# Causal cross-attention followed by a product-key expert feed-forward layer, per batch

A Trainium2 kernel in raw Bass, and a series of changes to it. Each change is traced through the code, then its result is given.

The kernel pipelines the batches over passes `it`: `front` (attention, normalisation, key similarities), `pick` (top choices turned into one-hot matrices), `dense` (down-projection and gelu) and `tail` (output) each run one pass behind the one before. Every pass has `SLOTS` = 16 slots, and in each slot PE, ScalarE, VectorE and GpSimd issue their share in program order; three passes are peeled at the start, four at the end, and the rest form a `Fori` loop. In the dense part, pair `n` goes from `h_ps` through `gelu` to `w32`, which is split into `w_hi` and `w_lo` and multiplied with `up` into `acc`. Most rotating buffers have two or three slots, and counting semaphores such as `w_ready`, `w_hi_ready`, `w_lo_ready`, `up_done`, `copied` and `s_filled` order the engines. SP loads the inputs and stores `x1` once `out_ready` allows it.

## The inputs

The reference program's inputs, by name, type and shape:

~~~text
x: float32 [16, 256, 256]
ctx_1024: float32 [16, 256, 256]
L0_xattn_w_q: float32 [256, 256]
L0_xattn_w_k: float32 [256, 256]
L0_xattn_w_v: float32 [256, 256]
L0_ffn_w_q: float32 [2048, 256]
L0_ffn_keys: float32 [8, 64, 2, 128]
L0_ffn_expert_down: float32 [4096, 256]
L0_ffn_expert_up: float32 [4096, 256]
L0_ffn_norm_w: float32 [256]
~~~

## The kernel

This version passes the check below. Parts that the changes do not touch are left out, as marked.

~~~python
from contextlib import ExitStack
import concourse.bass as bass
from concourse import mybir
def cross_attention_and_expert_ffn(
    nc: bass.Bass,
    x: bass.AP,
    ctx: bass.AP,
    attn_wq: bass.AP,
    attn_wk: bass.AP,
    attn_wv: bass.AP,
    ffn_wq: bass.AP,
    ffn_keys: bass.AP,
    expert_down: bass.AP,
    expert_up: bass.AP,
    norm_w: bass.AP,
    out: bass.AP,
):
    F32, F16 = mybir.dt.float32, mybir.dt.float16
    U16, I32 = mybir.dt.uint16, mybir.dt.int32
    ALU = mybir.AluOpType
    ACT = mybir.ActivationFunctionType
    X = mybir.AxisListType.X
    P = 128
    NBATCH, NTOK, D = x.shape
    NT = NTOK // P
    ND = D // P
    NHEAD, NKEY, _, DK = ffn_keys.shape
    K = 8
    NPICK = NHEAD * K
    NEXP = NKEY * NKEY
    NE = NEXP // P
    NPAIR = NE // 2
    NSIM = 2 * NHEAD * NKEY
    BANK = 512
    GT = 16
    HG = GT // 2
    NG = P // GT
    SLOTS = NPAIR
    TURN_AT, S_AT = 4, 7
    UP_AT = 5
    HOT_AT = (4, 6, 7, 8, 9, 10, 11, 12)
    FILLS = 12
    NEG = -3.0e38
    assert NT == 2 and ND == 2 and NPICK * 2 == P and NKEY * 2 == P and SLOTS == 2 * NG
    Z_SCALE = 2.0**10
    FULL = 2.0**14
    PICK_SCALE = 2.0**13
    HEADROOM = 2.0**-11
    ONE_OVER = 2130706432.0
    EXPONENT = 0x7F800000
    C_NORM, C_FRONT, C_SEARCH, C_PICK, C_HOT, C_FINAL = 16, 23, 64, 54, 16, 4
    es = ExitStack()
    with es:
        def sb(name, shape, dt=F32):
            return es.enter_context(nc.sbuf_tensor(name, shape, dt))
        def sem(name):
            return es.enter_context(nc.semaphore(name))
        down_t = sb("down_t", [P, 2, ND, NEXP], F16)
        up = sb("up", [P, NE, 2, D], F16)
        keys_q = sb("keys_q", [P, 2, ND, NSIM], F16)
        wqk = sb("wqk", [P, ND, D])
        wv = sb("wv", [P, ND, D])
# ... lines 63 to 130 left out
        bank = [es.enter_context(nc.psum_tensor(f"bank{i}", [P, BANK], F32)) for i in range(8)]
# ... lines 132 to 185 left out
        s_filled = sem("s_filled")
        s_stored = sem("s_stored")
        dve_pick = sem("dve_pick")
        dve_hot = sem("dve_hot")
        h_filled = sem("h_filled")
        gelu_ready = sem("gelu_ready")
        w_ready = sem("w_ready")
        w_hi_ready = sem("w_hi_ready")
        w_lo_ready = sem("w_lo_ready")
        up_done = sem("up_done")
        dve_final = sem("dve_final")
        out_ready = sem("out_ready")
        out_stored = sem("out_stored")
        COPIES = ["ctx_t", "normed_t", "q_t", "v", "probs_t", "z_hi", "sim0", "sim1", "sim2", "sim3"]
        NCOPY = len(COPIES)
        def copy_no(b, name):
            return b * NCOPY + COPIES.index(name) + 1
        def after(eng, semaphore, count):
            if isinstance(count, int) and count <= 0:
                return
            eng.wait_ge(semaphore, count)
        def settle(eng):
            eng.sem_inc(settled, 1)
        class Steps:
            def __init__(self, eng, semaphore, start=0):
                self.eng, self.semaphore, self.start, self.n = eng, semaphore, start, 0
            def add(self, instruction):
                instruction.then_inc(self.semaphore, 1)
                self.n += 1
            def met(self):
                self.eng.wait_ge(self.semaphore, self.start + self.n)
            def link(self, instruction):
                self.add(instruction)
                self.met()
        STAGES = dict(front=(0, NBATCH), following=(0, NBATCH - 1), pick=(1, NBATCH + 1), dense=(2, NBATCH + 2),
                      tail=(3, NBATCH + 3))
        def passes(eng, body, extra=lambda it: None):
            def peeled(its):
                for it in its:
                    body(it, {s for s, (a, z) in STAGES.items() if a <= it < z})
                    extra(it)
            peeled(range(0, 3))
            with eng.Fori(3, NBATCH - 1) as it:
                body(it, set(STAGES))
            peeled(range(NBATCH - 1, NBATCH + 3))
        def lagged(stages, k, lag):
            return "dense" in stages if k >= lag else "tail" in stages
        def flat(t):
            return t.rearrange("p a d -> p (a d)")
        block = es.enter_context(nc.Block())
        @block.sync
        def _(sp):
            def weight(dst, src, semaphore):
                sp.dma_start(dst, src).then_inc(semaphore, 16)
            def halves(w):
                return w.rearrange("(a p) n -> p a n", p=P)
            weight(attn_in[:, 0], halves(attn_wq), attn_loaded)
            weight(attn_in[:, 1], halves(attn_wk), attn_loaded)
            sp.dma_start(x_in[:], x[0].rearrange("(t p) d -> p t d", p=P)).then_inc(x_loaded, 16)
            sp.dma_start(ctx_in[:], ctx[0].rearrange("(t p) d -> p t d", p=P)).then_inc(ctx_loaded, 16)
            weight(wv[:], halves(attn_wv), wv_loaded)
            kv = ffn_keys.rearrange("(g h) k s c -> (h k) s g c", h=2)
            for s in range(2):
                weight(keys_in[:, s], kv[:, s], keys_loaded)
            weight(ffn_wq_in, ffn_wq.rearrange("(g p) d -> p g d", p=P), keys_loaded)
            sp.dma_start(norm_col, norm_w.rearrange("(a p) -> p a", p=P),
                         allow_slow_non_contiguous=True).then_inc(keys_loaded, 16)
            weight(norm_row, norm_w.partition_broadcast(P), down_loaded)
            for w, src, semaphore in ((down_in, expert_down, down_loaded), (up_in, expert_up, up_loaded)):
                for a in range(2):
                    weight(w[a * NKEY : (a + 1) * NKEY],
                           src.rearrange("(i j2 jp) d -> jp i j2 d", j2=NE, jp=2)[a], semaphore)
            def load_x(b):
                after(sp, x1_ready, b)
                sp.dma_start(x_in[:], x[b].rearrange("(t p) d -> p t d", p=P)).then_inc(x_loaded, 16)
            def load_ctx(b):
                after(sp, front_filled, (b - 1) * FILLS + 4 if not isinstance(b, int) or b > 0 else 0)
                sp.dma_start(ctx_in[:], ctx[b].rearrange("(t p) d -> p t d", p=P)).then_inc(ctx_loaded, 16)
            def body(it, stages):
                if "tail" in stages:
                    sp.wait_ge(out_ready, it - 2)
                    sp.dma_start(
                        out[it - 3].rearrange("(t p) d -> p t d", p=P), x1[:, it % 3, :, :]
                    ).then_inc(out_stored, 16)
                if "front" in stages and not (isinstance(it, int) and it == NBATCH - 1):
                    load_ctx(it + 1)
                    load_x(it + 1)
            for it in range(0, 3):
                body(it, {"front"})
            with sp.Fori(3, NBATCH - 1) as it:
                body(it, {"front", "tail"})
            for it in range(NBATCH - 1, NBATCH + 3):
                body(it, {"tail"})
            sp.wait_ge(out_stored, 16 * NBATCH)
        @block.gpsimd
        def _(pool):
            st = Steps(pool, setup_pool)
            st.add(nc.gpsimd.memset(ident[:], 0.0))
            st.add(nc.gpsimd.memset(ident16[:], 0.0))
            st.add(nc.gpsimd.memset(causal[:], 0.0))
            st.add(nc.gpsimd.memset(hot_b[:].rearrange("p a b c t -> p (a b c t)"), 0.0))
            st.add(nc.gpsimd.iota(col[:], [[1, P], [0, GT]], base=0, channel_multiplier=0,
                                  allow_small_or_imprecise_dtypes=True))
            st.met()
            for m in (ident, ident16):
                st.add(nc.gpsimd.affine_select(out=m[:], in_=m[:], compare_op=ALU.not_equal, fill=1.0, base=0,
                                               pattern=[[-1, P]], channel_multiplier=1))
            for c in (0, 2 * P):
                st.add(nc.gpsimd.affine_select(out=causal[:, c : c + P], in_=causal[:, c : c + P],
                                               compare_op=ALU.is_ge, fill=NEG, base=0,
                                               pattern=[[-1, P]], channel_multiplier=1))
            st.met()
            nc.gpsimd.memset(newton[:], 0.0).then_inc(consts, 1)
            rmax = bass.bass_isa.ReduceOp.max
            pool.wait_ge(key_max_ready, 1)
            nc.gpsimd.partition_all_reduce(key_scale, key_max, P, rmax).then_inc(key_max_shared, 1)
            pool.wait_ge(down_loaded, 16 * 3)
            nc.gpsimd.tensor_tensor(down_in, down_in, norm_row.unsqueeze(1).to_broadcast([P, NE, D]),
                                    ALU.mult).then_inc(down_normed, 1)
            pool.wait_ge(experts_max_ready, 1)
            nc.gpsimd.partition_all_reduce(all_max, up_max, P, rmax).then_inc(experts_max_shared, 1)
            pool.wait_ge(scales_ready, 1)
            nc.gpsimd.tensor_tensor(up_in, up_in, up_scale.unsqueeze(1).to_broadcast([P, NE, D]),
                                    ALU.mult).then_inc(up_scaled, 1)
            for i in range(NG):
                tiles = slice(i * NE // NG, (i + 1) * NE // NG)
                pool.wait_ge(up_hi_ready, i + 1)
                nc.gpsimd.tensor_tensor(up[:, tiles, 1, :], up_in[:, tiles], up[:, tiles, 0, :],
                                        ALU.subtract).then_inc(up_lo_ready, 1)
            def body(it, stages):
                for k in range(SLOTS):
                    n = (it - 2) * NPAIR + k
                    if "dense" in stages:
                        if k == 0:
                            pool.wait_ge(s_stored, (it - 1) * NG)
                        pool.wait_ge(gelu_ready, n + 1)
                        after(pool, w_lo_ready, n - 1)
                        after(pool, w_hi_ready, n - 1)
                        nc.gpsimd.tensor_tensor(w32[:, k % 2], gelu[:], s_all[:, it % 2, 2 * k : 2 * k + 2, :],
                                                ALU.mult).then_inc(w_ready, 1)
                    if lagged(stages, k, 1):
                        pool.wait_ge(w_hi_ready, n)
                        after(pool, up_done, n - 2)
                        nc.gpsimd.tensor_tensor(w_lo[:, (k - 1) % 2], w32[:, (k - 1) % 2], w_hi[:, (k - 1) % 2],
                                                ALU.subtract).then_inc(w_lo_ready, 1)
            passes(pool, body)
        @block.scalar
        def _(act):
            act.wait_ge(attn_turned, 1)
            for w in range(2):
                nc.scalar.activation(flat(attn_t[:, w]), bank[w][:], ACT.Copy).then_inc(attn_t_ready, 1)
            act.wait_ge(wqk_made, 1)
            nc.scalar.activation(flat(wqk[:]), bank[2][:], ACT.Copy, scale=float(D) ** -0.5).then_inc(wqk_ready, 1)
            act.wait_ge(keys_turned, 1)
            for s in range(2):
                nc.scalar.activation(keys_t[:, s], bank[4 + s][:], ACT.Copy).then_inc(keys_t_ready, 1)
            def copy(dst, src, **kw):
                nc.scalar.activation(dst, src, ACT.Copy, **kw).then_inc(copied, 1)
            def body(it, stages):
                for k in range(SLOTS):
                    n = (it - 2) * NPAIR + k
                    if "dense" in stages:
                        act.wait_ge(h_filled, n + 1)
                        after(act, w_ready, n)
                        for e in range(2):
                            g = nc.scalar.activation(gelu[:, e, :], h_ps[k % 2][:, e * NTOK : (e + 1) * NTOK],
                                                     ACT.Gelu, scale=gelu_scale[:, 2 * k + e : 2 * k + e + 1])
                        g.then_inc(gelu_ready, 1)
                    if lagged(stages, k, 1):
                        act.wait_ge(w_ready, n)
                        after(act, up_done, n - 2)
                        nc.scalar.activation(w_hi[:, (k - 1) % 2], w32[:, (k - 1) % 2], ACT.Copy).then_inc(w_hi_ready, 1)
                    if "pick" in stages:
                        b = it - 1
                        if S_AT <= k < S_AT + NG:
                            g = k - S_AT
                            if g == 0:
                                after(act, w_ready, (b - 1) * NPAIR)
                            act.wait_ge(s_filled, b * NG + g + 1)
                            tiles = s_all[:, (it + 1) % 2].rearrange("p j (t n) -> p t j n", t=NT)
                            for half in range(2):
                                at = g * GT + half * HG
                                s = nc.scalar.activation(
                                    tiles[:, :, :, at : at + HG],
                                    s_ps[half][:].rearrange("p (t j n) -> p t j n", t=NT, n=HG), ACT.Copy,
                                    scale=s_scale[:, 0:1])
                            s.then_inc(s_stored, 1)
                    if "front" in stages:
                        b = it
                        def filled(i):
                            act.wait_ge(front_filled, b * FILLS + i + 1)
                        if k == 0:
                            filled(0)
# ... lines 379 to 384 left out
                        if k == 3:
                            act.wait_ge(scores_masked, b + 1)
                            for t, cols in ((0, slice(0, P)), (1, slice(P, 3 * P))):
                                nc.scalar.activation(probs[:, cols], probs[:, cols], ACT.Exp, bias=neg_max[:, t : t + 1],
                                                     accum_out=row_sum[:, t : t + 1]).then_inc(probs_ready, 1)
                        if k == 4:
                            filled(4)
                            copy(flat(v[:]), f_ps[1][:])
                            filled(5)
                            copy(probs_t, f_ps[0][:, 0 : 3 * P])
                        if k == 7:
                            filled(7)
                            after(act, h_filled, (it - 2) * NPAIR)
                            copy(flat(z16[:, it % 3, 0]), f_ps[1][:])
                        if 8 <= k < 12:
                            i = k - 8
                            filled(8 + i)
                            after(act, sims_used, (b - 1) * NT + i // 2 + 1 if not isinstance(b, int) or b > 0 else 0)
                            copy(sims[:, i // 2, (i % 2) * BANK : (i % 2 + 1) * BANK], f_ps[i % 2][:])
                    if isinstance(it, int) and it == 1 and UP_AT <= k < UP_AT + NG:
                        i = k - UP_AT
                        tiles = slice(i * NE // NG, (i + 1) * NE // NG)
                        act.wait_ge(up_scaled, 1)
                        nc.scalar.activation(up[:, tiles, 0, :], up_in[:, tiles], ACT.Copy).then_inc(up_hi_ready, 1)
                    if "pick" in stages:
                        b = it - 1
                        if k == TURN_AT:
                            act.wait_ge(picks_turned, b + 1)
                            after(act, hot_ready, b * NG * NT)
                            nc.scalar.activation(picks_t[:].rearrange("p q t -> p (q t)"),
                                                 s_ps[0][:].bitcast(F16)[:, 0 : 4 * P], ACT.Copy).then_inc(picks_t_ready, 1)
            def experts(it):
                if it != 0:
                    return
                act.wait_ge(row_scale_ready, 1)
                for q in range(NE // 4 + 1):
                    if q < NE // 4:
                        for j in range(4 * q, 4 * q + 4):
                            nc.scalar.activation(down_in[:, j, :], down_in[:, j, :], ACT.Copy,
                                                 scale=row_max[:, j : j + 1]).then_inc(down_scaled, 1)
                    if q > 0:
                        for a in range(ND):
                            g = (q - 1) * ND + a
                            act.wait_ge(down_turned, g + 1)
                            nc.scalar.activation(down_t[:, 0, a, (q - 1) * BANK : q * BANK], bank[g % 4][:],
                                                 ACT.Copy).then_inc(down_hi_ready, 1)
            passes(act, body, experts)
        @block.vector
        def _(dve):
            st = Steps(dve, setup_dve)
            def ts(o, i, s1, s2, op0, op1=None):
                return nc.vector.tensor_scalar(o, i, s1, s2, op0, op1) if op1 is not None else nc.vector.tensor_scalar(
                    o, i, s1, s2, op0)
            def power_of_two(o, i, steps):
                steps.link(ts(o.bitcast(I32), i.bitcast(I32), EXPONENT, None, ALU.bitwise_and))
            def inverse(o, i, steps):
                steps.link(ts(o.bitcast(I32), i.bitcast(I32), -1.0, ONE_OVER, ALU.mult, ALU.add))
            def keys():
# ... lines 443 to 449 left out
                nc.vector.tensor_reduce(key_max, flat(keys_raw), X, ALU.max,
                                        apply_absolute_value=True).then_inc(key_max_ready, 1)
                dve.wait_ge(key_max_shared, 1)
                st.link(ts(key_scale, key_scale, 1e-30, None, ALU.max))
# ... lines 454 to 456 left out
                st.link(nc.vector.tensor_copy(keys_q[:, 0], keys_raw))
                nc.vector.tensor_tensor(keys_q[:, 1], keys_raw, keys_q[:, 0], ALU.subtract).then_inc(keys_q_ready, 1)
            def down_scales():
                dve.wait_ge(down_normed, 1)
                st.link(nc.vector.tensor_reduce(row_max, down_in, X, ALU.max, apply_absolute_value=True))
                st.add(nc.vector.tensor_reduce(up_max[:, 0:1], row_max, X, ALU.max))
                st.link(ts(row_max, row_max, 1e-30, None, ALU.max))
                power_of_two(row_scale, row_max, st)
                st.add(ts(gelu_scale[:], row_scale, 1.0 / (FULL * Z_SCALE), None, ALU.mult))
                inverse(row_max, row_scale, st)
                st.link(ts(row_max, row_max, FULL, None, ALU.mult))
                dve.sem_inc(row_scale_ready, 1)
            def up_largest():
                dve.wait_ge(up_loaded, 16 * 2)
                st.link(nc.vector.tensor_reduce(up_max[:, 1:2], flat(up_in), X, ALU.max, apply_absolute_value=True))
                dve.sem_inc(experts_max_ready, 1)
            def experts(it):
                if it != 0:
                    return
                dve.wait_ge(experts_max_shared, 1)
                st.link(ts(all_max, all_max, 1e-30, None, ALU.max))
                power_of_two(all_max, all_max, st)
                inverse(up_scale, all_max[:, 1:2], st)
                st.link(ts(up_scale, up_scale, FULL, None, ALU.mult))
                dve.sem_inc(scales_ready, 1)
                st.link(ts(up_exp, all_max[:, 1:2], 1.0 / FULL, None, ALU.mult))
                inverse(s_scale[:], all_max[:, 0:1], st)
                st.link(ts(s_scale[:], s_scale[:], HEADROOM, None, ALU.mult))
                st.link(ts(out_scale[:], all_max[:, 0:1], up_exp, 1.0 / (PICK_SCALE * HEADROOM), ALU.mult, ALU.mult))
                st.link(ts(out_scale[:], out_scale[:], key_exp, 1.0 / (FULL * Z_SCALE), ALU.mult, ALU.mult))
                for g in range(NE * ND // 4):
                    a, q = g % ND, g // ND
                    cols = slice(q * BANK, (q + 1) * BANK)
                    dve.wait_ge(down_hi_ready, g + 1)
                    nc.vector.tensor_tensor(down_t[:, 1, a, cols], bank[g % 4][:], down_t[:, 0, a, cols],
                                            ALU.subtract).then_inc(down_lo_ready, 1)
            def normalise(src, steps, factor, eps, scale, ready):
                for t in range(NT):
                    steps.add(nc.vector.bn_stats(stats[:, t, :], src(t)))
                steps.met()
                settle(dve)
                for t in range(NT):
                    steps.add(nc.vector.bn_aggr(mean_var[:, t, :], stats[:, t, :]))
                steps.met()
                steps.link(ts(var[:], mean_var[:, :, 1], factor, eps, ALU.mult, ALU.add))
                steps.link(ts(rstd[:].bitcast(I32), var[:].bitcast(I32), 1, None, ALU.logical_shift_right))
                steps.link(ts(rstd[:].bitcast(I32), rstd[:].bitcast(I32), -1.0, float(0x5F3759DF), ALU.mult, ALU.add))
                for _ in range(3):
                    steps.link(nc.vector.tensor_tensor(newton[:], rstd[:], rstd[:], ALU.mult))
                    steps.link(nc.vector.scalar_tensor_tensor(newton[:], newton[:], -0.5, var[:], ALU.mult, ALU.mult))
                    steps.link(nc.vector.scalar_tensor_tensor(rstd[:], newton[:], 1.5, rstd[:], ALU.add, ALU.mult))
                if scale != 1.0:
                    steps.link(ts(rstd[:], rstd[:], scale, None, ALU.mult))
                for t in range(NT):
                    last = ts(normed[:, t, :], src(t), mean_var[:, t, 0:1], rstd[:, t : t + 1], ALU.subtract, ALU.mult)
                    last.then_inc(ready, 1)
            def layernorm_x(b):
                steps = Steps(dve, dve_norm, b * C_NORM)
                dve.wait_ge(x_loaded, 16 * (b + 1))
                after(dve, front_filled, (b - 1) * FILLS + 8 if not isinstance(b, int) or b > 0 else 0)
                normalise(lambda t: x_in[:, t, :], steps, 1.0, 1e-5, 1.0, normed_ready)
                assert steps.n == C_NORM, steps.n
            def search(t, at, b):
                steps = Steps(dve, dve_search, b * C_SEARCH + (2 * t + at) * 2 * NHEAD)
                if not at:
                    dve.wait_ge(copied, copy_no(b, "sim1" if t == 0 else "sim3"))
                    if t == 0:
                        after(dve, picks_ready, b)
                else:
                    steps.met()
                settle(dve)
                for s in range(2):
                    for h in range(NHEAD):
                        c = (s * NHEAD + h) * NKEY
                        if at:
                            steps.add(nc.vector.max_index(top_at[:, s, t, h, :], top[:, s, t, h, :], sims[:, t, c : c + NKEY]))
                        else:
                            steps.add(nc.vector.max(top[:, s, t, h, :], sims[:, t, c : c + NKEY]))
                if at:
                    steps.met()
                    dve.sem_inc(sims_used, 1)
# ... lines 538 to 554 left out
            def find_ranks(pick):
                at = best_at.rearrange("p t h k -> p (t h k)")
                pick.add(ts(rank[:, 0], at, 3, None, ALU.logical_shift_right))
                pick.add(ts(rank[:, 1], at, K - 1, None, ALU.bitwise_and))
                pick.add(nc.vector.tensor_copy(top_at16, top_at[:]))
                pick.met()
            def mark_ranks(pick):
                pick.add(nc.vector.tensor_tensor(
                    hit, rank.rearrange("p s n -> p (s n)").unsqueeze(2).to_broadcast([P, 2 * NT * NPICK, K]),
                    col[:, 0:K, 0].unsqueeze(1).to_broadcast([P, 2 * NT * NPICK, K]), ALU.is_equal))
                pick.add(nc.vector.tensor_reduce(wmax[:], best[:, :, :, 0], X, ALU.max))
                pick.met()
# ... lines 567 to 588 left out
                def code(q):
                    return picks[:, q].rearrange("p t k -> p (t k)")
# ... lines 591 to 595 left out
            def one_hot(g, b, hot):
                if g == 0:
                    dve.wait_ge(picks_t_ready, b + 1)
                after(dve, s_filled, b * NG + g - 1)
                cols = slice(g * GT, (g + 1) * GT)
                hot.add(nc.vector.tensor_tensor(
                    hot_a[:, g % 2], picks_t[:, 0, cols].unsqueeze(1).to_broadcast([P, P, GT]), col[:], ALU.is_equal))
                after(dve, hot_ready, (b * NG + g) * NT)
                hot.add(nc.vector.tensor_tensor(
                    hot_j[:], picks_t[:, 1, cols].unsqueeze(1).to_broadcast([P, NE, GT]), col[:, 0:NE, :], ALU.is_equal))
                hot.met()
                for t in range(NT):
                    rows = slice(t * NPICK, (t + 1) * NPICK)
                    nc.vector.tensor_tensor(
                        hot_b[rows, g % 2, :, t * NE : (t + 1) * NE, :],
                        hot_j[rows].unsqueeze(1).to_broadcast([NPICK, 2, NE, GT]),
                        picks_t[rows, 2:4, cols].unsqueeze(2).to_broadcast([NPICK, 2, NE, GT]),
                        ALU.mult).then_inc(hot_ready, 1)
            def body(it, stages):
                front = Steps(dve, dve_front, it * C_FRONT)
                pick = Steps(dve, dve_pick, (it - 1) * C_PICK)
                hot = Steps(dve, dve_hot, (it - 1) * C_HOT)
                fin = Steps(dve, dve_final, (it - 3) * C_FINAL)
                for k in range(SLOTS):
                    if "pick" in stages:
                        b = it - 1
                        if k == 0:
                            best_sums(b, pick)
                        if k == 1:
                            find_ranks(pick)
                    if "tail" in stages and k == 2:
                        dve.wait_ge(up_done, (it - 2) * NPAIR)
                        for half in range(2):
                            for t in range(NT):
                                o = x1[:, it % 3, t, :]
                                fin.add(nc.vector.scalar_tensor_tensor(
                                    o, acc[t][:, half * D : (half + 1) * D], token_scale[:, it % 3, t : t + 1], o,
                                    ALU.mult, ALU.add))
                            fin.met()
                        dve.sem_inc(out_ready, 1)
                    if "pick" in stages and k == 2:
                        mark_ranks(pick)
                    if "front" in stages:
                        b = it
                        if k == 2:
                            dve.wait_ge(front_filled, b * FILLS + 4)
                            after(dve, front_filled, (b - 1) * FILLS + 6 if not isinstance(b, int) or b > 0 else 0)
                            front.link(nc.vector.tensor_tensor(probs, f_ps[0][:, 0 : 3 * P], causal[:], ALU.add))
                            front.add(nc.vector.tensor_reduce(neg_max[:, 0:1], probs[:, 0:P], X, ALU.max, negate=True))
                            front.link(nc.vector.tensor_reduce(neg_max[:, 1:2], probs[:, P : 3 * P], X, ALU.max,
                                                               negate=True))
# ... lines 647 to 651 left out
                    if "front" in stages:
                        b = it
                        if k == 5:
                            dve.wait_ge(probs_ready, 2 * (b + 1))
                            front.link(nc.vector.reciprocal(inv_sum[:], row_sum[:]))
                            dve.wait_ge(front_filled, b * FILLS + 7)
                            after(dve, out_stored, (it - 2) * 16)
                            for t in range(NT):
                                front.add(nc.vector.scalar_tensor_tensor(
                                    x1[:, it % 3, t, :], f_ps[1][:, t * D : (t + 1) * D], inv_sum[:, t : t + 1],
                                    x_in[:, t, :], ALU.mult, ALU.add))
                            front.met()
                            dve.sem_inc(x1_ready, 1)
                            normalise(lambda t: x1[:, it % 3, t, :], front, 1.0 + 1e-6, 1e-11, Z_SCALE, z_ready)
                        if k == 7:
                            dve.wait_ge(copied, copy_no(b, "z_hi"))
                            after(dve, h_filled, (it - 2) * NPAIR)
                            nc.vector.tensor_tensor(flat(z16[:, it % 3, 1]), f_ps[1][:], flat(z16[:, it % 3, 0]),
                                                    ALU.subtract).then_inc(z_lo_ready, 1)
                        if isinstance(it, int) and it == 0 and k == 8:
                            down_scales()
                        if isinstance(it, int) and it == 0 and k == 12:
                            up_largest()
                        if k in (10, 11):
                            search(0, k == 11, b)
                        if k in (13, 14):
                            search(1, k == 14, b)
                    if "pick" in stages and k in HOT_AT[1:]:
                        one_hot(HOT_AT.index(k), it - 1, hot)
                    if "following" in stages and k == 12:
                        layernorm_x(it + 1)
                for name, steps, count, stage in (("front", front, C_FRONT, "front"), ("pick", pick, C_PICK, "pick"),
                                                  ("hot", hot, C_HOT, "pick"), ("final", fin, C_FINAL, "tail")):
                    assert steps.n == (count if stage in stages else 0), (name, steps.n)
            dve.wait_ge(consts, 1)
            layernorm_x(0)
# ... lines 688 to 690 left out
        def _(pe):
# ... lines 692 to 721 left out
            def experts(it):
                if it == 1:
                    pe.wait_ge(up_lo_ready, NG)
                if it != 0:
                    return
                pe.wait_ge(keys_raw_ready, 1)
                for g in range(NE * ND // 4):
                    a, q = g % ND, g // ND
                    pe.wait_ge(down_scaled, 4 * (q + 1))
                    after(pe, down_lo_ready, g - 3)
                    for i in range(4):
                        t = turn(bank[g % 4][:, i * P : (i + 1) * P], down_in[:, 4 * q + i, a * P : (a + 1) * P], ident[:])
                    t.then_inc(down_turned, 1)
                pe.wait_ge(down_lo_ready, NE * ND // 4)
            def body(it, stages):
                for k in range(SLOTS):
                    n = (it - 2) * NPAIR + k
                    if "dense" in stages:
                        if k == 0:
                            pe.wait_ge(z_lo_ready, it - 1)
                        after(pe, gelu_ready, n - 1)
                        for e in range(2):
                            j = 2 * k + e
                            terms = [(gp, zp, a) for gp, a in ((0, 0), (0, 1), (1, 0), (1, 1)) for zp in range(2 - gp)]
                            for i, (gp, zp, a) in enumerate(terms):
                                h = mm(h_ps[k % 2][:, e * NTOK : (e + 1) * NTOK], down_t[:, gp, a, j * P : (j + 1) * P],
                                       z16[:, (it + 1) % 3, zp, a, :], start=(i == 0), stop=(i == len(terms) - 1))
                        h.then_inc(h_filled, 1)
                    if "pick" in stages:
                        b = it - 1
                        if S_AT <= k < S_AT + NG:
                            g = k - S_AT
                            pe.wait_ge(hot_ready, (b * NG + g + 1) * NT)
                            if g == 0:
                                pe.wait_ge(picks_t_ready, b + 1)
                            else:
                                pe.wait_ge(s_stored, b * NG + g)
                            for i in range(GT):
                                o = s_ps[i // HG][:].rearrange("p (j t) -> p j t", t=HG)
                                for part in range(2):
                                    m = mm(o[:, :, i % HG], hot_a[:, g % 2, :, i], hot_b[:, g % 2, part, :, i],
                                           start=(part == 0), stop=(part == 1))
                            m.then_inc(s_filled, 1)
                    if "front" in stages:
                        front(it, k)
                    if lagged(stages, k, 2):
                        j = (k - 2) % NPAIR
                        pe.wait_ge(w_hi_ready, n - 1)
                        pe.wait_ge(w_lo_ready, n - 1)
                        if j == 0:
                            after(pe, out_ready, it - 2)
                        for t in range(NT):
                            for e in range(2):
                                cols = slice(t * P, (t + 1) * P)
                                mm(acc[t][:, 0 : 2 * D], w_hi[:, j % 2, e, cols],
                                   up[:, 2 * j + e].rearrange("p q d -> p (q d)"),
                                   start=(j == 0 and e == 0), stop=False)
                                u = mm(acc[t][:, 0:D], w_lo[:, j % 2, e, cols], up[:, 2 * j + e, 0, :],
                                       start=False, stop=(j == NPAIR - 1 and e == 1))
                        u.then_inc(up_done, 1)
                    if "front" in stages and k == 7:
                        pe.wait_ge(z_ready, NT * (it + 1))
                        turn_tiles(f_ps[1], normed)
                    if "pick" in stages:
                        b = it - 1
                        if k == TURN_AT:
                            pe.wait_ge(picks_ready, b + 1)
                            after(pe, s_stored, b * NG)
                            turned = s_ps[0][:].bitcast(F16)
                            for q in range(4):
                                t = turn(turned[:, q * P : (q + 1) * P], picks[:, q].rearrange("p t k -> p (t k)"),
                                         ident16[:])
                            t.then_inc(picks_turned, 1)
            def fill(m):
                m.then_inc(front_filled, 1)
            def turn_tiles(dst, src):
                for a in range(ND):
                    for t in range(NT):
                        m = turn(dst[:, a * NTOK + t * P : a * NTOK + (t + 1) * P], src[:, t, a * P : (a + 1) * P],
                                 ident[:])
                fill(m)
            def front(b, k):
                def from_(name):
                    pe.wait_ge(copied, copy_no(b, name))
                if k == 0:
                    pe.wait_ge(ctx_loaded, 16 * (b + 1))
                    after(pe, copied, copy_no(b - 1, "sim2") if not isinstance(b, int) or b > 0 else 0)
                    turn_tiles(f_ps[0], ctx_in)
                    pe.wait_ge(normed_ready, NT * (b + 1))
                    after(pe, copied, copy_no(b - 1, "sim3") if not isinstance(b, int) or b > 0 else 0)
                    turn_tiles(f_ps[1], normed)
# ... lines 813 to 844 left out
                if 8 <= k < 12:
                    i = k - 8
                    t, c = i // 2, i % 2
                    if i == 0:
                        if isinstance(b, int) and b == 0:
                            pe.wait_ge(keys_q_ready, 1)
                        from_("z_hi")
                        pe.wait_ge(z_lo_ready, b + 1)
                    else:
                        from_(f"sim{i - 2}") if i >= 2 else None
# ... lines 855 to 860 left out
_INS = ["x", "ctx_1024", "L0_xattn_w_q", "L0_xattn_w_k", "L0_xattn_w_v", "L0_ffn_w_q", "L0_ffn_keys",
        "L0_ffn_expert_down", "L0_ffn_expert_up", "L0_ffn_norm_w"]
def kernel(**inputs):
# ... lines 864 to 868 left out
    for name in _INS:
        a = np.ascontiguousarray(inputs[name])
        arrays[f"in_{name}"] = a
        args.append(nc.dram_tensor(f"in_{name}", a.shape, mybir.dt.from_np(a.dtype), kind="ExternalInput").ap())
    shape = arrays["in_x"].shape
    args.append(nc.dram_tensor("out_dram", shape, mybir.dt.float32, kind="ExternalOutput").ap())
# ... lines 875 to 877 left out
~~~

## The check

Each version is built for the chip and then run in the instruction-level simulator with its race detector on. The run must end, and the outputs must be finite and agree with the reference within bounds. A version can fail by a data race (a PSUM bank conflict among them), a semaphore race, a deadlock, NaN or inf, wrong values, a read of memory that it has not written, or a refusal by the build. The simulator fills memory that was never written with NaN and refuses most reads of bytes that still belong to an earlier tile.

## Change 1, to the kernel above

This one passes the check and is taken as given; some later changes start from it.

~~~diff
--- before.py
+++ after.py
@@ -228,6 +228,14 @@
             with eng.Fori(3, NBATCH - 1) as it:
                 body(it, set(STAGES))
             peeled(range(NBATCH - 1, NBATCH + 3))
+        def low_part(engine, eng, it, k):
+            n = (it - 2) * NPAIR + k
+            eng.wait_ge(w_hi_ready, n)
+            after(eng, up_done, n - 2)
+            engine.tensor_tensor(w_lo[:, (k - 1) % 2], w32[:, (k - 1) % 2], w_hi[:, (k - 1) % 2],
+                                 ALU.subtract).then_inc(w_lo_ready, 1)
+        def front_over(it):
+            return isinstance(it, int) and it > NBATCH
         def lagged(stages, k, lag):
             return "dense" in stages if k >= lag else "tail" in stages
         def flat(t):
~~~

## Change 2, on top of change 1

~~~diff
--- before.py
+++ after.py
@@ -36,9 +36,10 @@
     HG = GT // 2
     NG = P // GT
     SLOTS = NPAIR
-    TURN_AT, S_AT = 4, 7
+    TURN_AT = 4
+    S_AT = (7, 9, 10, 11, 12, 13, 14, 15)
     UP_AT = 5
-    HOT_AT = (4, 6, 7, 8, 9, 10, 11, 12)
+    HOT_AT = (4, 7, 8, 9, 10, 11, 12, 13)
     FILLS = 12
     NEG = -3.0e38
     assert NT == 2 and ND == 2 and NPICK * 2 == P and NKEY * 2 == P and SLOTS == 2 * NG
@@ -331,11 +332,8 @@
                         after(pool, w_hi_ready, n - 1)
                         nc.gpsimd.tensor_tensor(w32[:, k % 2], gelu[:], s_all[:, it % 2, 2 * k : 2 * k + 2, :],
                                                 ALU.mult).then_inc(w_ready, 1)
-                    if lagged(stages, k, 1):
-                        pool.wait_ge(w_hi_ready, n)
-                        after(pool, up_done, n - 2)
-                        nc.gpsimd.tensor_tensor(w_lo[:, (k - 1) % 2], w32[:, (k - 1) % 2], w_hi[:, (k - 1) % 2],
-                                                ALU.subtract).then_inc(w_lo_ready, 1)
+                    if lagged(stages, k, 1) and not front_over(it):
+                        low_part(nc.gpsimd, pool, it, k)
             passes(pool, body)
         @block.scalar
         def _(act):
@@ -365,8 +363,8 @@
                         nc.scalar.activation(w_hi[:, (k - 1) % 2], w32[:, (k - 1) % 2], ACT.Copy).then_inc(w_hi_ready, 1)
                     if "pick" in stages:
                         b = it - 1
-                        if S_AT <= k < S_AT + NG:
-                            g = k - S_AT
+                        if k in S_AT:
+                            g = S_AT.index(k)
                             if g == 0:
                                 after(act, w_ready, (b - 1) * NPAIR)
                             act.wait_ge(s_filled, b * NG + g + 1)
@@ -625,6 +623,8 @@
                 hot = Steps(dve, dve_hot, (it - 1) * C_HOT)
                 fin = Steps(dve, dve_final, (it - 3) * C_FINAL)
                 for k in range(SLOTS):
+                    if lagged(stages, k, 1) and front_over(it):
+                        low_part(nc.vector, dve, it, k)
                     if "pick" in stages:
                         b = it - 1
                         if k == 0:
@@ -680,10 +680,14 @@
                             down_scales()
                         if isinstance(it, int) and it == 0 and k == 12:
                             up_largest()
-                        if k in (10, 11):
-                            search(0, k == 11, b)
-                        if k in (13, 14):
-                            search(1, k == 14, b)
+                        first = 14 if isinstance(it, int) and it == 1 else 10
+                        if k in (first, first + 1):
+                            search(0, k == first + 1, b)
+                        if first == 14 and k == 15:
+                            search(1, False, b)
+                            search(1, True, b)
+                        if first == 10 and k in (14, 15):
+                            search(1, k == 15, b)
                     if "pick" in stages and k in HOT_AT[1:]:
                         one_hot(HOT_AT.index(k), it - 1, hot)
                     if "following" in stages and k == 12:
@@ -757,8 +761,8 @@
                         h.then_inc(h_filled, 1)
                     if "pick" in stages:
                         b = it - 1
-                        if S_AT <= k < S_AT + NG:
-                            g = k - S_AT
+                        if k in S_AT:
+                            g = S_AT.index(k)
                             pe.wait_ge(hot_ready, (b * NG + g + 1) * NT)
                             if g == 0:
                                 pe.wait_ge(picks_t_ready, b + 1)
~~~

The change makes `S_AT` a tuple, shifts `HOT_AT`, retimes the `search` calls, and moves the last passes' `w_lo` subtraction from GpSimd to VectorE. Two things are to be checked: whether the increments of `w_lo_ready` by the two engines are ordered so that each awaited count identifies one write, and whether the retimed `search` and `one_hot` calls leave no circular wait through `s_filled` and `copied`.

Write N for `(NBATCH - 1) * NPAIR - 1`. In pass `NBATCH`, slot 15, GpSimd has `n` = N: it issues the `w32` product that raises `w_ready` to N + 1, and only then `low_part`, which raises `w_lo_ready` to N. VectorE's first `low_part`, one pass later in slot 0, has `n` = N + 1. It awaits `w_hi_ready` >= N + 1, which ScalarE raises after `w_ready` >= N + 1, and `up_done` >= N - 1, for which PE needed `w_lo_ready` >= N - 1 only.

So neither wait covers GpSimd's last subtraction, and either engine can lift `w_lo_ready` from N - 1 to N. PE, in that slot 0, runs `pe.wait_ge(w_lo_ready, n - 1)` for N and then reads slot 0 of `w_lo`. VectorE's increment stands for slot 1, so it can admit PE before GpSimd has written slot 0.

At the second place, `one_hot(g)` awaits PE's group g - 2, filled in no later slot, and PE's group g follows `one_hot(g)` by two slots or more. `search` awaits ScalarE slots 9 and 11. The shared semaphore is what breaks.

Verdict: it fails with a semaphore race.

Result: the version failed with a semaphore race.

~~~text
SemaphoreRace: DVE (I-3785) increments semaphore 158:w_lo_ready from 239 to 240 and is not ordered after PE (I-7381)'s wait for it >= 239, which can be met by Pool (I-763) (incremented it to 239) and also by this update: on hardware the wait may pass after either.
~~~

## Change 3, on top of change 1

~~~diff
--- before.py
+++ after.py
@@ -36,9 +36,10 @@
     HG = GT // 2
     NG = P // GT
     SLOTS = NPAIR
-    TURN_AT, S_AT = 4, 7
+    TURN_AT = 4
+    S_AT = (7, 9, 10, 11, 12, 13, 14, 15)
     UP_AT = 5
-    HOT_AT = (4, 6, 7, 8, 9, 10, 11, 12)
+    HOT_AT = (4, 7, 8, 9, 10, 11, 12, 13)
     FILLS = 12
     NEG = -3.0e38
     assert NT == 2 and ND == 2 and NPICK * 2 == P and NKEY * 2 == P and SLOTS == 2 * NG
@@ -192,6 +193,7 @@
         w_ready = sem("w_ready")
         w_hi_ready = sem("w_hi_ready")
         w_lo_ready = sem("w_lo_ready")
+        w_lo_late = sem("w_lo_late")
         up_done = sem("up_done")
         dve_final = sem("dve_final")
         out_ready = sem("out_ready")
@@ -228,12 +230,19 @@
             with eng.Fori(3, NBATCH - 1) as it:
                 body(it, set(STAGES))
             peeled(range(NBATCH - 1, NBATCH + 3))
+        LATE = (NBATCH - 1) * NPAIR - 1
         def low_part(engine, eng, it, k):
             n = (it - 2) * NPAIR + k
             eng.wait_ge(w_hi_ready, n)
             after(eng, up_done, n - 2)
             engine.tensor_tensor(w_lo[:, (k - 1) % 2], w32[:, (k - 1) % 2], w_hi[:, (k - 1) % 2],
-                                 ALU.subtract).then_inc(w_lo_ready, 1)
+                                 ALU.subtract).then_inc(w_lo_late if front_over(it) else w_lo_ready, 1)
+        def after_low_part(eng, it, k):
+            n = (it - 2) * NPAIR + k
+            if isinstance(it, int) and n - 2 >= LATE:
+                eng.wait_ge(w_lo_late, n - 1 - LATE)
+            else:
+                after(eng, w_lo_ready, n - 1)
         def front_over(it):
             return isinstance(it, int) and it > NBATCH
         def lagged(stages, k, lag):
@@ -327,15 +336,12 @@
                         if k == 0:
                             pool.wait_ge(s_stored, (it - 1) * NG)
                         pool.wait_ge(gelu_ready, n + 1)
-                        after(pool, w_lo_ready, n - 1)
+                        after_low_part(pool, it, k)
                         after(pool, w_hi_ready, n - 1)
                         nc.gpsimd.tensor_tensor(w32[:, k % 2], gelu[:], s_all[:, it % 2, 2 * k : 2 * k + 2, :],
                                                 ALU.mult).then_inc(w_ready, 1)
-                    if lagged(stages, k, 1):
-                        pool.wait_ge(w_hi_ready, n)
-                        after(pool, up_done, n - 2)
-                        nc.gpsimd.tensor_tensor(w_lo[:, (k - 1) % 2], w32[:, (k - 1) % 2], w_hi[:, (k - 1) % 2],
-                                                ALU.subtract).then_inc(w_lo_ready, 1)
+                    if lagged(stages, k, 1) and not front_over(it):
+                        low_part(nc.gpsimd, pool, it, k)
             passes(pool, body)
         @block.scalar
         def _(act):
@@ -365,8 +371,8 @@
                         nc.scalar.activation(w_hi[:, (k - 1) % 2], w32[:, (k - 1) % 2], ACT.Copy).then_inc(w_hi_ready, 1)
                     if "pick" in stages:
                         b = it - 1
-                        if S_AT <= k < S_AT + NG:
-                            g = k - S_AT
+                        if k in S_AT:
+                            g = S_AT.index(k)
                             if g == 0:
                                 after(act, w_ready, (b - 1) * NPAIR)
                             act.wait_ge(s_filled, b * NG + g + 1)
@@ -625,6 +631,8 @@
                 hot = Steps(dve, dve_hot, (it - 1) * C_HOT)
                 fin = Steps(dve, dve_final, (it - 3) * C_FINAL)
                 for k in range(SLOTS):
+                    if lagged(stages, k, 1) and front_over(it):
+                        low_part(nc.vector, dve, it, k)
                     if "pick" in stages:
                         b = it - 1
                         if k == 0:
@@ -757,8 +765,8 @@
                         h.then_inc(h_filled, 1)
                     if "pick" in stages:
                         b = it - 1
-                        if S_AT <= k < S_AT + NG:
-                            g = k - S_AT
+                        if k in S_AT:
+                            g = S_AT.index(k)
                             pe.wait_ge(hot_ready, (b * NG + g + 1) * NT)
                             if g == 0:
                                 pe.wait_ge(picks_t_ready, b + 1)
@@ -775,7 +783,7 @@
                     if lagged(stages, k, 2):
                         j = (k - 2) % NPAIR
                         pe.wait_ge(w_hi_ready, n - 1)
-                        pe.wait_ge(w_lo_ready, n - 1)
+                        after_low_part(pe, it, k)
                         if j == 0:
                             after(pe, out_ready, it - 2)
                         for t in range(NT):
~~~

The change respaces `S_AT` and `HOT_AT` and moves the last passes' `w_lo` subtraction to VectorE, counted on a new semaphore, `w_lo_late`. Two things are to be checked: whether `LATE` equals the number of `w_lo_ready` increments, so that `after_low_part` always awaits the right write, and whether VectorE's `low_part` waits form no cycle with the `up_done` and `out_ready` waits.

GpSimd calls `low_part` 15 times in pass 2 and 16 times in each of passes 3 to `NBATCH`: 15 + 16 * (NBATCH - 2) increments of `w_lo_ready`, which equals `LATE`. VectorE calls it 16 times in pass `NBATCH + 1` and once more in slot 0 of the last pass: 17 increments of `w_lo_late`. A reader at `n` needs write n - 1. From `n - 2 >= LATE` that is VectorE's number n - 1 - LATE, and PE's last `n`, NBATCH * 16 + 1, asks for 17. Each semaphore has one incrementing engine, so each count names one write.

VectorE's `low_part` in slot 2 of pass `NBATCH + 1` has `n` = LATE + 3. Its `up_done` count, LATE + 1, comes from PE's slot 1. Its `w_hi_ready` count needs ScalarE's slot 2, hence `h_filled` from PE's slot 2, which PE issues ahead of its `out_ready` wait. GpSimd's product for it needs `w_lo_late` >= 1, from slot 0. VectorE therefore reaches `dve.sem_inc(out_ready, 1)` without PE's slot 2 projection, and PE then proceeds. In other slots `w_hi_ready` leads at most to PE's `h_filled` in the same slot, and the chain's other waits point to earlier ones. The respaced slots close no loop either: `one_hot(g)` awaits PE's group g - 2, filled in no later slot, and PE's group g follows `one_hot(g)` by two slots or more.

Verdict: it passes the check.

Result: the version passed the check.

## Change 4, on top of change 3

~~~diff
--- before.py
+++ after.py
@@ -688,10 +688,14 @@
                             down_scales()
                         if isinstance(it, int) and it == 0 and k == 12:
                             up_largest()
-                        if k in (10, 11):
-                            search(0, k == 11, b)
-                        if k in (13, 14):
-                            search(1, k == 14, b)
+                        first = 14 if isinstance(it, int) and it == 1 else 10
+                        if k in (first, first + 1):
+                            search(0, k == first + 1, b)
+                        if first == 14 and k == 15:
+                            search(1, False, b)
+                            search(1, True, b)
+                        if first == 10 and k in (14, 15):
+                            search(1, k == 15, b)
                     if "pick" in stages and k in HOT_AT[1:]:
                         one_hot(HOT_AT.index(k), it - 1, hot)
                     if "following" in stages and k == 12:
@@ -783,7 +787,7 @@
                     if lagged(stages, k, 2):
                         j = (k - 2) % NPAIR
                         pe.wait_ge(w_hi_ready, n - 1)
-                        after_low_part(pe, it, k)
+                        pe.wait_ge(w_lo_ready, n - 1)
                         if j == 0:
                             after(pe, out_ready, it - 2)
                         for t in range(NT):
~~~

The change moves the `search` calls to later slots and makes PE's wait before the up-projection name `w_lo_ready` in every pass in place of `after_low_part`. Two things are to be checked: whether `w_lo_ready` reaches every count `n - 1` that PE awaits, the last passes included, and whether the `search` calls still run in the order that the `dve_search` start counts assume.

`w_lo_ready` is raised by `low_part` only where `front_over(it)` is false, and GpSimd makes those calls: 15 in pass 2 and 16 in each pass from 3 to `NBATCH`, which is `LATE` in total. VectorE's calls in the last two passes raise `w_lo_late`. PE in pass `NBATCH + 1`, slot 0, has `n` = LATE + 1 and awaits `w_lo_ready` >= LATE, which is met. In slot 1 `n` is LATE + 2, and `pe.wait_ge(w_lo_ready, n - 1)` asks for LATE + 1. No increment remains to supply it.

PE stops there, before its slot 2 matmuls. ScalarE in slot 2 awaits `h_filled` >= LATE + 4, which those matmuls raise, so it never issues the next `w_hi`. VectorE in slot 2 awaits `w_hi_ready` >= LATE + 3 in `low_part`, ahead of its output step, so `out_ready` stays short of `it - 2` and SP's store waits too.

The `search` calls keep the order (0, False), (0, True), (1, False), (1, True), matching offsets 0, 16, 32 and 48. Their place holds; the engines block on the dead count.

Verdict: it deadlocks.

Result: the version deadlocked.

~~~text
DeadlockException: Deadlock detected!
simulate(): machine quiescent with 40 timeline(s) still parked — deadlock:
  core 0 I-122: parked on SemWait { wait: SyncWait { sync_type: semaphore, id: 162, ant_name: Some("out_ready"), wait_mode: sem_ge_imm, wait_value: Some(15), wait_reg: None }, receive_overhead_ns: 0 }
  core 0 I-1852: parked on SemWait { wait: SyncWait { sync_type: semaphore, id: 154, ant_name: Some("h_filled"), wait_mode: sem_ge_imm, wait_value: Some(243), wait_reg: None }, receive_overhead_ns: 4 }
  core 0 I-3790: parked on SemWait { wait: SyncWait { sync_type: semaphore, id: 157, ant_name: Some("w_hi_ready"), wait_mode: sem_ge_imm, wait_value: Some(242), wait_reg: None }, receive_overhead_ns: 11 }
[cut]
~~~

## Change 5, on top of change 3

~~~diff
--- before.py
+++ after.py
@@ -340,8 +340,11 @@
                         after(pool, w_hi_ready, n - 1)
                         nc.gpsimd.tensor_tensor(w32[:, k % 2], gelu[:], s_all[:, it % 2, 2 * k : 2 * k + 2, :],
                                                 ALU.mult).then_inc(w_ready, 1)
-                    if lagged(stages, k, 1) and not front_over(it):
-                        low_part(nc.gpsimd, pool, it, k)
+                    if lagged(stages, k, 1):
+                        pool.wait_ge(w_hi_ready, n)
+                        after(pool, up_done, n - 2)
+                        nc.gpsimd.tensor_tensor(w_lo[:, (k - 1) % 2], w32[:, (k - 1) % 2], w_hi[:, (k - 1) % 2],
+                                                ALU.subtract).then_inc(w_lo_ready, 1)
             passes(pool, body)
         @block.scalar
         def _(act):
@@ -688,10 +691,14 @@
                             down_scales()
                         if isinstance(it, int) and it == 0 and k == 12:
                             up_largest()
-                        if k in (10, 11):
-                            search(0, k == 11, b)
-                        if k in (13, 14):
-                            search(1, k == 14, b)
+                        first = 14 if isinstance(it, int) and it == 1 else 10
+                        if k in (first, first + 1):
+                            search(0, k == first + 1, b)
+                        if first == 14 and k == 15:
+                            search(1, False, b)
+                            search(1, True, b)
+                        if first == 10 and k in (14, 15):
+                            search(1, k == 15, b)
                     if "pick" in stages and k in HOT_AT[1:]:
                         one_hot(HOT_AT.index(k), it - 1, hot)
                     if "following" in stages and k == 12:
~~~

The change has GpSimd issue the `w_lo` subtraction in every pass with an increment of `w_lo_ready`, keeps VectorE's `low_part` call, and moves the `search` calls later. Two things are to be checked: whether every write of a `w_lo` slot is ordered against any other write and PE's reads of it, and whether the `search` calls still match the `dve_search` start counts.

In pass `NBATCH + 1`, slot 0, `n` is LATE + 1. GpSimd now issues its subtraction into `w_lo[:, (k - 1) % 2]`, slot 1, and VectorE's `low_part` writes the same slot in the same pass. Both await `w_hi_ready` >= LATE + 1 and `up_done` >= LATE - 1. The first follows ScalarE's wait for `w_ready` >= LATE + 1, which GpSimd raised in slot 15 of the pass before, ahead of this subtraction. The second counts PE's projections up to slot 15 of that earlier pass.

Nothing VectorE awaits therefore comes after GpSimd's write, and the two writes of slot 1 are unordered. The separate semaphores do not help: VectorE never awaits `w_lo_ready` here. PE in slot 1 awaits `w_lo_late` >= 1, so its read is unordered against GpSimd's write as well. The write pair is met first, because PE's read follows VectorE's write. Both engines form the same difference from the same operands; what is missing is the order.

At the second place, the four `search` calls keep the order of offsets 0, 16, 32 and 48, so that count holds.

Verdict: it fails with a data race.

Result: the version failed with a data race.

~~~text
RaceCondition: Single-core race (core 0)
WRITE(w_lo) without proper synchronization with prior op WRITE(w_lo) which is Pool instruction #512, but this WRITE is only synchronized with Pool instructions through #509.
Prior Instruction I-771 :  PL TensorTensor wait:S[up_done]>=238 out=[dt.float16@w_lo_set+512:[[1024, 128], [1, 512]]] in=[dt.float32@w32_set+512:[[1024, 128], [1, 512]], dt.float16@w_hi_set+512:[[1024, 128], [1, 512]]] op=AluOpType.subtract  update:S[w_lo_ready]++1
Current Instruction I-3836 : DVE TensorTensor wait:S[up_done]>=238 out=[dt.float16@w_lo_set+512:[[1024, 128], [1, 512]]] in=[dt.float32@w32_set+512:[[1024, 128], [1, 512]], dt.float16@w_hi_set+512:[[1024, 128], [1, 512]]] op=AluOpType.subtract  update:S[w_lo_late]++1
~~~
